# A change to a kernel

A Trainium2 kernel in raw Bass. Each change is traced through the code before it is run; then its result is given, and at the end why.

## The inputs

From the reference program:

~~~python
kernel_name = 'mk_adj_resnorm_d1_adj_512_ba9077'
_drawn_inputs = setup_inputs
def setup_inputs(seed: int = 0):
    np.random.seed(seed)
    _w = jnp.asarray
    def _rec_inputs():
        import jax
        import jax.numpy as jnp
        _gk = jax.random.key(seed)
        x = 7.22e-05 + 1 * jax.random.normal(jax.random.fold_in(_gk, 1), (128, 64, 512), jnp.float32)
        _a = jax.random.bernoulli(jax.random.fold_in(_gk, 2), 0.125, (64, 64))
        _a = jnp.logical_or(_a, jnp.swapaxes(_a, -1, -2))
        _a = jnp.logical_or(_a, jnp.eye(64, dtype=bool))
        adj = _a.astype(jnp.int32)
        return x, adj
    x, adj = _rec_inputs()
    def _L0_gnn_setup():
        import jax, jax.numpy as jnp
        import numpy as np
        LEAKY_ALPHA = 0.01
        NEG_INF = -1000000000.0
        LN_EPS = 1e-05
        def _gat_heads(x, adj, W, a):
            O = W.shape[-1]
            Wh = jnp.einsum('bnf,hfo->bhno', x, W)
            f1 = jnp.einsum('bhno,ho->bhn', Wh, a[:, :O])
            f2 = jnp.einsum('bhno,ho->bhn', Wh, a[:, O:])
            e = f1[:, :, :, None] + f2[:, :, None, :]
            e = jnp.where(e > 0, e, LEAKY_ALPHA * e)
            e = jnp.where(adj[None, None] > 0, e, NEG_INF)
            attn = jax.nn.softmax(e, axis=-1)
            return jnp.einsum('bhnm,bhmo->bhno', attn, Wh)
        key = jax.random.key(seed)
        ks = jax.random.split(key, 10)
        B, N, F_in, F_hid, H, F_out, D_ff = (8, 2048, 512, 512, 4, 512, 512)
        s = 0.05
        return {'enc_inputs': jax.random.normal(ks[0], (B, N, F_in), jnp.float32), 'adj': jax.random.randint(ks[1], (N, N), 0, 2, jnp.int32), 'W_heads': jax.random.normal(ks[2], (H, F_in, F_hid), jnp.float32) * s, 'a_heads': jax.random.normal(ks[3], (H, 2 * F_hid), jnp.float32) * s, 'W_out': jax.random.normal(ks[4], (H * F_hid, F_out), jnp.float32) * s, 'a_out': jax.random.normal(ks[5], (2 * F_out,), jnp.float32) * s, 'w1': jax.random.normal(ks[6], (F_out, D_ff), jnp.float32) * s, 'b1': jnp.zeros((D_ff,), jnp.float32), 'w2': jax.random.normal(ks[7], (D_ff, F_out), jnp.float32) * s, 'b2': jnp.zeros((F_out,), jnp.float32), 'ln_gamma': jnp.ones((F_out,), jnp.float32), 'ln_beta': jnp.zeros((F_out,), jnp.float32)}
    _L0_gnn_all = _L0_gnn_setup()
    _L0_gnn_in = {k: v for k, v in _L0_gnn_all.items() if k in ('W_heads', 'a_heads', 'W_out', 'a_out', 'w1', 'b1', 'w2', 'b2', 'ln_gamma', 'ln_beta', )}
    del _L0_gnn_all
    return {
        "x": x,
        "adj": adj,
        "L0_gnn_W_heads": _L0_gnn_in["W_heads"],
        "L0_gnn_a_heads": _L0_gnn_in["a_heads"],
        "L0_gnn_W_out": _L0_gnn_in["W_out"],
        "L0_gnn_a_out": _L0_gnn_in["a_out"],
        "L0_gnn_w1": _L0_gnn_in["w1"],
        "L0_gnn_b1": _L0_gnn_in["b1"],
        "L0_gnn_w2": _L0_gnn_in["w2"],
        "L0_gnn_b2": _L0_gnn_in["b2"],
        "L0_gnn_ln_gamma": _L0_gnn_in["ln_gamma"],
        "L0_gnn_ln_beta": _L0_gnn_in["ln_beta"],
    }
def setup_inputs(seed=0):
    import zlib
    import numpy as np
    out = dict(_drawn_inputs(seed))
    spreads = {'L0_gnn_b1': (0.0, 0.1),
     'L0_gnn_b2': (0.0, 0.1),
     'L0_gnn_ln_gamma': (1.0, 0.2),
     'L0_gnn_ln_beta': (0.0, 0.1)}
    factors = {}
    for name, (base, spread) in spreads.items():
        noise = np.random.default_rng([zlib.crc32(name.encode()), seed]).standard_normal(out[name].shape)
        drawn = base * np.exp(spread * noise) if base else spread * noise
        out[name] = jnp.asarray(drawn.astype(out[name].dtype))
    for name, factor in factors.items():
        out[name] = (out[name] * factor).astype(out[name].dtype)
    return out
~~~

## The kernel

This version passes the check below. Parts that the changes do not touch are left out, as marked.

~~~python
from contextlib import ExitStack
import numpy as np
def build(nc, x, x_t, adj, w_heads, w_heads_t, a_heads, w_out, a_out, w1, b1, w2, b2, gamma, beta, mid, out):
    import concourse.bass as bass
    from concourse import mybir
    F32, F32R = mybir.dt.float32, mybir.dt.float32r
    ALU, ACT = mybir.AluOpType, mybir.ActivationFunctionType
    AX = mybir.AxisListType.X
    P = 128
    N = adj.shape[0]
    NH, F, O = w_heads.shape
    FT = F // P
    OT = O // P
    CB = 4
    CP = CB // 2
    T = CB * N
    CHUNKS = x.shape[0] // T
    TILES = NH * OT
    GQ = FT * CP
    LAG = 3
    RING = LAG + 1
    ALPHA = 0.01
    MASKED, OPEN = -1.0e9, 3.0e38
    DT = w1.shape[1] // P
    EPS = 1e-5
    x_v = x.rearrange("(a p) f -> p a f", p=P)
    mid_v = mid.rearrange("(a p) f -> p a f", p=P)
    assert w1.shape == (O, DT * P) and w2.shape == (DT * P, F) and DT == FT and O == F
    assert CB == NH and 2 * N == P and T == 256 and F == 512 and O == 512 and CHUNKS % 2 == 0 and CHUNKS > 4
    with ExitStack() as ctx:
        def sb(name, shape, dt=F32):
            return ctx.enter_context(nc.sbuf_tensor(name, shape, dt))
        def sem(name):
            return ctx.enter_context(nc.semaphore(name))
        with nc.sbuf_tensor("wh_raw", [P, NH, FT, O], F32) as wh_raw, \
                nc.sbuf_tensor("wo_raw", [P, TILES, O], F32) as wo_raw:
            pass
        with nc.sbuf_tensor("below_wt", [P, NH, FT, O], F32), \
                nc.sbuf_tensor("wt_raw", [P, NH, OT, F], F32) as wt_raw:
            pass
        with ExitStack() as feed_forward:
            def sb_ff(name, shape, dt=F32):
                return feed_forward.enter_context(nc.sbuf_tensor(name, shape, dt))
            with nc.sbuf_tensor("w1_raw", [P, FT, DT * P], F32) as w1_raw, \
                    nc.sbuf_tensor("w2_raw", [P, DT, F], F32) as w2_raw:
# ... lines 46 to 62 left out
        wh_hi = sb("wh_hi", [P, NH, FT, O], F32R)
        x_split = sb("x_split", [P, CB, F], F32R)
        attn_t_hi = sb("attn_t_hi", [P, CP, NH, P], F32R)
        attn_t_lo = sb("attn_t_lo", [P, CP, NH, P], F32R)
# ... lines 67 to 69 left out
        with nc.sbuf_tensor("diag", [P, 2, CP, NH, N], F32R) as diag:
            pass
        with nc.sbuf_tensor("x_t_lo", [P, CP, FT, P], F32R) as x_t_lo:
            pass
        attn = sb("attn", [P, 2, CP, NH, N])
        with nc.sbuf_tensor("x_first", [P, CB, F], F32) as x_first, \
                nc.sbuf_tensor("a_cols", [P, NH, OT, 2 * NH], F32) as a_cols, \
                nc.sbuf_tensor("u_rows", [P, F], F32) as u_rows, \
                nc.sbuf_tensor("x_t_first", [P, FT, CP, P], F32R) as x_t_first:
            pass
        g_hi = sb("g_hi", [P, NH, FT, T], F32R)
        g_lo = sb("g_lo", [P, NH, FT, T], F32R)
        with nc.sbuf_tensor("f_buf", [P, CP, P], F32) as f_buf:
# ... lines 83 to 85 left out
        with nc.sbuf_tensor("h_full", [P, RING, T], F32) as h_full:
# ... lines 87 to 94 left out
        with nc.sbuf_tensor("x_t_hi_rest", [P, FT // 2, CP, P], F32R) as x_t_hi_rest:
# ... lines 96 to 109 left out
        inv_std = sb("inv_std", [P, 2, CP])
        eps = sb("eps", [P, 1])
        ident = sb("ident", [P, P])
        u_then_batch = sb("u_then_batch", [P, FT * 4 * NH + P], F32R)
        node_ident = sb("node_ident", [P, N])
        with nc.sbuf_tensor("adj_i", [P, N], mybir.dt.int32) as adj_i:
            pass
        limit = sb("limit", [P, N])
        def bank(name):
            return ctx.enter_context(nc.psum_tensor(name, [P, 512], F32))
        t_ps = [[bank(f"t_ps{k}{p}") for p in range(CP)] for k in range(2)]
        h_ps = [bank(f"h_ps{k}") for k in range(2)]
        x_ps = [bank(f"x_ps{k}") for k in range(2)]
        g_banks = h_ps + x_ps
        u_rows_ps, u_ps = t_ps[0]
        ot_ps, hid_ps, y_ps = x_ps[0], h_ps, t_ps[CHUNKS % 2]
        adj_in, a_row_in = sem("adj_in"), sem("a_row_in")
        a_cols_in, x_first_in = sem("a_cols_in"), sem("x_first_in")
        wt_in = [sem(f"wt_in{h}") for h in range(NH)]
        wh_in = [sem(f"wh_in{h}") for h in range(NH)]
        wo_in = [sem(f"wo_in{k}") for k in range(2)]
        x_in, x_t_in, mid_out = sem("x_in"), sem("x_t_in"), sem("mid_out")
        const_step, const_done, limit_done = sem("const_step"), sem("const_done"), sem("limit_done")
        wh_hi_done, wh_lo_done = sem("wh_hi_done"), sem("wh_lo_done")
        u_hi_done = sem("u_hi_done")
        folded, u_rows_done, u_ps_done, u_done = sem("folded"), sem("u_rows_done"), sem("u_ps_done"), sem("u_done")
        wo_hi_done, wo_lo_done = sem("wo_hi_done"), sem("wo_lo_done")
        x_hi_done, x_lo_done = sem("x_hi_done"), sem("x_lo_done")
        f2_step = sem("f2_step")
        logits_ps, logits_sb = sem("logits_ps"), sem("logits_sb")
        x_t_hi_done, x_t_lo_done, logits_mm, f_rows_done = (
            sem("x_t_hi_done"), sem("x_t_lo_done"), sem("logits_mm"), sem("f_rows_done"))
        diag_done, spread_ps, scores_done, exps_done = (
            sem("diag_done"), sem("spread_ps"), sem("scores_done"), sem("exps_done"))
        attn_done, attn_t_ps, attn_t_hi_done, attn_t_lo_done = (
            sem("attn_done"), sem("attn_t_ps"), sem("attn_t_hi_done"), sem("attn_t_lo_done"))
        front_step, half_step = sem("front_step"), sem("half_step")
        diag0_done, spread0_ps, scores0_done, exps0_done = (
            sem("diag0_done"), sem("spread0_ps"), sem("scores0_done"), sem("exps0_done"))
        attn0_done, attn0_t_ps, attn0_t_hi_done, attn0_t_lo_done = (
            sem("attn0_done"), sem("attn0_t_ps"), sem("attn0_t_hi_done"), sem("attn0_t_lo_done"))
        g_ps, g_hi_done, g_lo_done = sem("g_ps"), sem("g_hi_done"), sem("g_lo_done")
        h_ps_done, h_exp, h_min, h_elu, h_hi_done, h_lo_done, t_done = (
# ... lines 153 to 185 left out
        HALF = TILES // 2
        HEAD_TILES = NH * FT
        wo_tiles = lambda v: (14, 15) if v == 15 else (v - 1,) if v >= 1 else ()
        both_halves = (slice(0, N), slice(N, P))
        attn_t_of = lambda s, to, e: s[to, :, :, :].rearrange("p a (g e) n -> p e (a g) n", e=2)[:, e, :, :]
# ... lines 191 to 195 left out
        def after(eng, what, count):
            if not isinstance(count, int) or count > 0:
                eng.wait_ge(what, count)
        LAST = CHUNKS - 1
        LAYERS_TILES, LAYERS_PAIRS = CHUNKS * TILES, CHUNKS * CP
# ... lines 201 to 206 left out
        def chunks(eng, iteration):
            iteration(0, 0, first=True, last=False)
            iteration(1, 1, first=False, last=False)
            with eng.Fori(1, CHUNKS // 2 - 1, 1) as i:
                iteration(i * 2, 0, first=False, last=False)
                iteration(i * 2 + 1, 1, first=False, last=False)
            iteration(CHUNKS - 2, 0, first=False, last=False)
            iteration(CHUNKS - 1, 1, first=False, last=True)
        @block.sync
        def _(sp):
            for half in range(2):
                sp.dma_start(adj_i[half * N:(half + 1) * N, :], adj).then_inc(adj_in, 16)
            def load_wo(k):
                part = slice(k * HALF, (k + 1) * HALF)
                sp.dma_start(wo_raw[:, part, :], w_out.rearrange("(v p) o -> p v o", p=P)[:, part, :])\
                    .then_inc(wo_in[k], 16)
            def load_x(c, b):
                sp.wait_ge(x_lo_done, c * CB + b)
                for half in range(2):
                    sp.dma_start(x_dup[half * N:(half + 1) * N, :],
                                 x[bass.ts(c * CB + b, N), :]).then_inc(x_in, 16)
            def load_x_t(c, p):
                if p == 0:
                    after(sp, attn_t_ps, c)
                sp.dma_start(attn_flat[:, p * F:(p + 1) * F], x_t[bass.ts(c * CP + p, P), :])\
                    .then_inc(x_t_in, 16)
            def both_x_t(c):
                for p in range(CP):
                    load_x_t(c, p)
            def tail(c, p):
                sp.wait_ge(o_elu, c * CP + p + 1)
                sp.dma_start(mid[bass.ts(c * CP + p, P), :], o_buf[:, :]).then_inc(mid_out, 16)
            def iteration(c, par, first, last):
                if first:
                    both_x_t(1)
                if not last:
                    for b in range(CB):
                        load_x(c + 1, b)
                if last:
                    sp.wait_ge(g_ps, CHUNKS * GQ)
                    load_o(0, 0)
                    load_o(1, 1)
                    sp.wait_ge(h_ps_done, LAST * TILES + 2 * OT)
                    sp.dma_start(w1_raw[:, :, :], w1.rearrange("(a p) d -> p a d", p=P)).then_inc(w_in, 16)
                    sp.dma_start(w2_raw[:, :, :], w2.rearrange("(a p) f -> p a f", p=P)).then_inc(w_in, 16)
                if not first:
                    tail(c - 1, 0)
                if has_second(c):
                    both_x_t(c + 2)
                if not first:
                    tail(c - 1, 1)
            def load_o(c, par):
                after(sp, ot_ps_done, (c - 1) * CP)
                after(sp, ob_done, (c - 1) * CP)
                sp.wait_ge(mid_out, (c + 1) * CP * 16)
                sp.dma_start(o_in[:, par, :, :], mid_v[:, bass.ds(c * CP, CP), :]).then_inc(o_load[par], 16)
            def load_x_again(c, par):
                after(sp, xb_done, (c - 1) * CP)
                sp.dma_start(x_again[:, par, :, :], x_v[:, bass.ds(c * CP, CP), :]).then_inc(x_load[par], 16)
            def save(c):
                for p in range(CP):
                    sp.wait_ge(res_done, c * CP + p + 1)
                    sp.dma_start(out[bass.ts(c * CP + p, P), :], res[:, p, :]).then_inc(store[p], 16)
            def ff_iteration(c, par, first, last):
                if not last and not first:
                    load_o(c + 1, 1 - par)
                    load_x_again(c + 1, 1 - par)
                if isinstance(c, int) and c == 1:
                    tail(LAST, 0)
                    tail(LAST, 1)
                if not first:
                    save(c - 1)
            def load_head(h):
                sp.dma_start(wh_raw[:, h, :, :], w_heads[h].rearrange("(a p) o -> p a o", p=P))\
                    .then_inc(wh_in[h], 16)
            sp.dma_start(a_cols[:, :, :, :].rearrange("p h a j -> p (h a j)"), a_heads).then_inc(a_cols_in, 16)
            for h in range(NH):
                sp.dma_start(wt_raw[:, h, :, :], w_heads_t[h].rearrange("(a p) f -> p a f", p=P))\
                    .then_inc(wt_in[h], 16)
                if h == 0:
                    for p in range(CP):
                        load_x_t(0, p)
            for half in range(2):
                sp.dma_start(x_first[half * N:(half + 1) * N, :, :],
                             x[0:CB * N, :].rearrange("(b n) f -> n b f", n=N)).then_inc(x_first_in, 16)
            for h in range(NH):
                load_head(h)
            sp.wait_ge(folded, 1)
            for k in range(2):
                load_wo(k)
            sp.dma_start(a_row[:, :, :].rearrange("p a o -> p (a o)"),
                         a_out[0:1, :].partition_broadcast(P)).then_inc(a_row_in, 16)
            sp.dma_start(b1_col[:, :], b1).then_inc(row_in, 16)
            chunks(sp, iteration)
            sp.wait_ge(h_ps_done, LAYERS_TILES)
            for to, row in ((b2_row, b2), (gamma_row, gamma), (beta_row, beta)):
                sp.dma_start(to[:, :], row.partition_broadcast(P)).then_inc(row_in, 16)
            load_x_again(0, 0)
# ... lines 305 to 310 left out
        def _(pe):
            mm, transpose = nc.tensor.matmul, nc.tensor.transpose
            def logits_rows(c):
                pe.wait_ge(x_t_lo_done, (c + 1) * 2)
                after(pe, g_lo_done, c * GQ - 1)
                for ft in range(FT):
                    parts = u_then_batch[:, ft * 4 * NH:ft * 4 * NH + P]
                    mm(x_ps[0][:, 0:T], parts, x_t_his(c, ft // 2)[:, ft % 2, :, :], start=ft == 0, stop=False)
                    last = mm(x_ps[0][:, 0:T], parts, x_t_lo[:, :, ft, :], start=False, stop=ft == FT - 1)
                last.then_inc(logits_mm, 1)
            def logits_of(c):
                pe.wait_ge(f_rows_done, c + 1)
                for p in range(CP):
                    part = slice(p * P, (p + 1) * P)
                    last = transpose(x_ps[0][:, T:2 * T][:, part], f_rows[:, part], ident[:, :])
                last.then_inc(logits_ps, 1)
            def spread(c):
                pe.wait_ge(diag_done, (c + 1) * 2)
                for k in range(2):
                    last = mm(x_ps[0][:, :], same_batch, diag[:, k, :, :, :].rearrange("p a h n -> p (a h n)"),
                              start=k == 0, stop=k == 1)
                last.then_inc(spread_ps, 1)
            def transpose_attn(c):
                pe.wait_ge(attn_done, c + 1)
                for p in range(CP):
                    for g in range(NH // 2):
                        k = p * NH // 2 + g
                        last = transpose(x_ps[0][:, k * P:(k + 1) * P], two_heads[:, p, g, :], ident[:, :])
                last.then_inc(attn_t_ps, 1)
            def spread_half(p):
                pe.wait_ge(of_half(p, diag0_done, diag_done), 2)
                for k in range(2):
                    last = mm(x_ps[p][:, p * T:(p + 1) * T], same_batch,
                              diag[:, k, p, :, :].rearrange("q h n -> q (h n)"), start=k == 0, stop=k == 1)
                last.then_inc(of_half(p, spread0_ps, spread_ps), 1)
            def transpose_half(p):
                pe.wait_ge(of_half(p, attn0_done, attn_done), 1)
                for g in range(NH // 2):
                    k = p * NH // 2 + g
                    last = transpose(x_ps[p][:, k * P:(k + 1) * P], two_heads[:, p, g, :], ident[:, :])
                last.then_inc(of_half(p, attn0_t_ps, attn_t_ps), 1)
            def gather(c, q):
                ft, p = g_turn(c, q)
                if first_of(c) and q == 0:
                    pe.wait_ge(attn0_t_lo_done, 2)
                    pe.wait_ge(x_lo_done, CB)
                elif q == (FT if first_of(c) else 0):
                    pe.wait_ge(attn_t_lo_done, c * 2 + 2)
                    pe.wait_ge(x_lo_done, (c + 1) * CB)
                if q < 2:
                    after(pe, h_elu, c * TILES - 1 + q)
                elif q == 3:
                    after(pe, o_elu, (c - 1) * CP)
                if q > 3:
                    pe.wait_ge(g_lo_done, c * GQ + q - 3)
                for b in range(2):
                    to = g_bank(c, q)[:, b * T:(b + 1) * T]
                    xb = x_split[:, 2 * p + b, ft * P:(ft + 1) * P]
                    mm(to, xb, attn_t_hi[:, p, :, b * N:(b + 1) * N], start=True, stop=False)
                    last = mm(to, xb, attn_t_lo[:, p, :, b * N:(b + 1) * N], start=False, stop=True)
                last.then_inc(g_ps, 1)
            def head(c, v):
                h, ot = v // OT, v % OT
                after(pe, h_elu, c * TILES + v - 1)
                to = h_ps[v % 2][:, 0:T]
                if v == 1:
                    pe.wait_ge(g_lo_done, (c + 1) * GQ)
                for ft in range(FT):
                    if v == 0:
                        pe.wait_ge(g_lo_done, c * GQ + (FT + ft + 1 if first_of(c) else max((ft + 1) * CP, 5)))
                    w_hi = wh_hi[:, h, ft, ot * P:(ot + 1) * P]
                    w_lo = wh_lo[:, h, ft, ot * P:(ot + 1) * P]
                    mm(to, w_hi, g_hi[:, h, ft, :], start=ft == 0, stop=False)
                    mm(to, w_hi, g_lo[:, h, ft, :], start=False, stop=False)
                    last = mm(to, w_lo, g_hi[:, h, ft, :], start=False, stop=ft == FT - 1)
                last.then_inc(h_ps_done, 1)
            def add_out(c, par, v, first=False):
# ... lines 388 to 392 left out
                for p in range(CP):
                    hh, hl = (s[:, v % RING, p * P:(p + 1) * P] for s in (h_hi, h_lo))
                    to = t_ps[par][p][:, :]
                    mm(to, hh, wo_hi[:, v, :], start=v == 0, stop=False)
                    mm(to, hh, wo_lo[:, v, :], start=False, stop=False)
                    last = mm(to, hl, wo_hi[:, v, :], start=False, stop=v == TILES - 1)
                last.then_inc(t_done, 1)
            def spread2(c, in_loop):
                pe.wait_ge(diag2_done, c + 1)
                if in_loop:
                    pe.wait_ge(g_lo_done, (c + 2) * GQ)
                else:
                    after(pe, o_elu, c * CP)
                mm(x_ps[1][:, 0:P], same_batch.bitcast(F32), attn2[:, :, :], start=True, stop=True)\
                    .then_inc(spread2_ps, 1)
            def transpose_attn2(c):
                pe.wait_ge(attn2_done, c + 1)
                for p in range(CP):
                    last = transpose(x_ps[1][:, p * P:(p + 1) * P], attn2_bd[:, p, :], ident[:, :])
                last.then_inc(attn2_t_ps, 1)
            def attend2(c, p):
# ... lines 414 to 420 left out
                mm(to, attn2_t_hi[:, p, :], t_lo[:, :], start=False, stop=False)
                mm(to, attn2_t_lo[:, p, :], t_hi[:, :], start=False, stop=True).then_inc(o_ps, 1)
            def iteration(c, par, first, last):
                second = isinstance(c, int) and c == 1
# ... lines 425 to 430 left out
                for v in range(TILES):
                    if first and v % OT == 0:
                        pe.wait_ge(wh_lo_done, FT * (v // OT + 1))
                    head(c, v)
                    if v >= LAG:
                        add_out(c, par, v - LAG, first)
                    if not first:
# ... lines 438 to 443 left out
                        if v == 13:
                            attend2(c - 1, 1)
                    if not last:
                        if v == (4 if first else 1):
                            logits_rows(c + 1)
                        if v == (5 if first else 3):
                            logits_of(c + 1)
                        if v == (8 if first else 6):
                            spread(c + 1)
                        if v == 12:
                            transpose_attn(c + 1)
            def transpose_o(c, par, turn, p):
                if p == 0:
                    pe.wait_ge(o_load[par], turn * 16)
                after(pe, ot_lo_done, c * CP + p)
                for ft in range(FT):
                    last = transpose(ot_ps[:, ft * P:(ft + 1) * P], o_in[:, par, p, ft * P:(ft + 1) * P],
                                     ident[:, :])
                last.then_inc(ot_ps_done, 1)
            def hidden(c, dt):
# ... lines 464 to 467 left out
                for ft in range(FT):
                    a, b = (w[:, ft, dt * P:(dt + 1) * P] for w in (w1_hi, w1_lo))
                    mm(to, a, ot_hi[:, ft, :], start=ft == 0, stop=False)
                    mm(to, a, ot_lo[:, ft, :], start=False, stop=False)
                    end = mm(to, b, ot_hi[:, ft, :], start=False, stop=ft == FT - 1)
                end.then_inc(hid_ps_done, 1)
            def result(c, p):
                after(pe, y_done, (c - 1) * CP + p + 1)
                if first_of(c):
                    pe.wait_ge(t_lo_done, LAST * CP)
                for dt in range(DT):
                    if p == 0:
                        pe.wait_ge(hid_lo_done, c * DT + dt + 1)
                    a, b = (s[:, dt, p * P:(p + 1) * P] for s in (hid_hi, hid_lo))
                    to = y_ps[p][:, :]
                    mm(to, a, w2_hi[:, dt, :], start=dt == 0, stop=False)
                    mm(to, a, w2_lo[:, dt, :], start=False, stop=False)
                    end = mm(to, b, w2_hi[:, dt, :], start=False, stop=dt == DT - 1)
                end.then_inc(y_ps_done, 1)
            def ff_iteration(c, par, last, next_turn):
                zeroth, second = first_of(c), isinstance(c, int) and c == 1
                if second:
                    attend2(LAST, 0)
                for dt in range(DT):
                    if zeroth and dt == 3:
                        spread2(LAST, False)
                    if second and dt == 2:
                        attend2(LAST, 1)
                    hidden(c, dt)
                for p in range(CP):
                    if zeroth and p == 1:
                        transpose_attn2(LAST)
                    if not last:
                        transpose_o(c + 1, 1 - par, next_turn, p)
                    result(c, p)
            pe.wait_ge(a_cols_in, 16)
            for h in range(NH):
                pe.wait_ge(wt_in[h], 16)
                for ot in range(OT):
                    last = mm(u_rows_ps[0:2 * NH, :], a_cols[:, h, ot, :], wt_raw[:, h, ot, :],
                              start=h == 0 and ot == 0, stop=h == NH - 1 and ot == OT - 1)
            last.then_inc(folded, 1)
            pe.wait_ge(const_done, 1)
            pe.wait_ge(u_rows_done, 1)
            for ft in range(FT):
                last = transpose(u_ps[:, ft * 2 * NH:(ft + 1) * 2 * NH], u_rows[0:2 * NH, ft * P:(ft + 1) * P],
                                 ident[0:2 * NH, 0:2 * NH])
            last.then_inc(u_ps_done, 1)
            pe.wait_ge(u_done, 1)
            logits_rows(0)
            logits_of(0)
            for p in range(CP):
                spread_half(p)
            for p in range(CP):
                transpose_half(p)
            chunks(pe, iteration)
            for v in range(TILES - LAG, TILES):
                add_out(LAST, LAST % 2, v)
# ... lines 526 to 534 left out
            ff_iteration(CHUNKS - 2, 0, False, CHUNKS // 2)
            ff_iteration(LAST, 1, True, None)
        @block.scalar
        def _(act):
            copy, exp = ACT.Copy, ACT.Exp
            def g_round(c, q):
                ft, p = g_turn(c, q)
                if q == 0:
                    after(act, h_ps_done, c * TILES)
                act.wait_ge(g_ps, c * GQ + q + 1)
                to = g_hi[:, :, ft, p * P:(p + 1) * P].rearrange("p h (b n) -> p b h n", b=2)
                act.activation(to, g_bank(c, q)[:, :].rearrange("p (b h n) -> p b h n", b=2, h=NH), copy)\
                    .then_inc(g_hi_done, 1)
            def x_round(c, b):
                act.wait_ge(x_in, (c * CB + b + 1 - CB) * 32)
                if b == 0:
                    act.wait_ge(g_ps, c * GQ)
                act.activation(x_split[:, b, :], x_dup[:, :], copy).then_inc(x_hi_done, 1)
            def x_t_round(c):
                act.wait_ge(x_t_in, (c + 1) * CP * 16)
                act.wait_ge(logits_ps, c)
                act.activation(x_t_hi[:, :, :, :], x_t_raw[:, 0:2, :, :], copy).then_inc(x_t_hi_done, 1)
                after(act, o_ps, (c - 2) * CP)
                act.activation(x_t_hi_rest[:, :, :, :], x_t_raw[:, 2:4, :, :], copy).then_inc(x_t_hi_done, 1)
            def f_rows_out(c):
                act.wait_ge(logits_mm, c + 1)
                act.activation(f_rows, x_ps[0][:, 0:T], copy).then_inc(f_rows_done, 1)
            def exps(c):
                act.wait_ge(scores_done, c + 1)
                act.activation(scores_g, scores_g, exp).then_inc(exps_done, 1)
            def attn_t_round(c, e):
                act.wait_ge(attn_t_ps, c + 1)
                after(act, g_ps, c * GQ)
                for to in both_halves:
                    last = act.activation(attn_t_of(attn_t_hi, to, e), attn_t_from(e), copy)
                last.then_inc(attn_t_hi_done, 1)
            def exps_half(p):
                act.wait_ge(of_half(p, scores0_done, scores_done), 1)
                act.activation(scores_of(p), scores_of(p), exp).then_inc(of_half(p, exps0_done, exps_done), 1)
            def half_t_round(p, e):
                act.wait_ge(of_half(p, attn0_t_ps, attn_t_ps), 1)
                for to in both_halves:
                    last = act.activation(half_t_of(attn_t_hi, to, e, p), half_t_from(e, p), copy)
                last.then_inc(of_half(p, attn0_t_hi_done, attn_t_hi_done), 1)
            def exps2(c):
                act.wait_ge(scores2_done, c + 1)
                act.activation(attn2[:, :, :], attn2[:, :, :], exp).then_inc(exps2_done, 1)
            def attn2_t_round(c):
                act.wait_ge(attn2_t_ps, c + 1)
                after(act, o_ps, c * CP)
                act.activation(attn2_t_hi[:, :, :].rearrange("p a n -> p (a n)"), x_ps[1][:, 0:CP * P], copy)\
                    .then_inc(attn2_t_hi_done, 1)
            def t_round(c, par, p):
                if p == 0:
                    act.wait_ge(t_done, (c + 1) * TILES)
                after(act, o_ps, c * CP + p)
                act.activation(t_hi[:, :], t_ps[par][p][:, :], copy).then_inc(t_hi_done, 1)
            def out_exp(c, p):
                act.wait_ge(o_ps, c * CP + p + 1)
                act.wait_ge(logits2_done, c + 1)
                after(act, mid_out, (c * CP + p) * 16)
                act.activation(o_buf[:, :], x_ps[1][:, :], exp).then_inc(o_exp, 1)
            def head_round(i):
                h, ft = i // FT, i % FT
                act.wait_ge(wh_in[h], 16)
                act.activation(wh_hi[:, h, ft, :], wh_raw[:, h, ft, :], copy).then_inc(wh_hi_done, 1)
            def iteration(c, par, first, last):
                for q in range(GQ):
                    g_round(c, q)
                for v in range(TILES):
                    act.wait_ge(h_ps_done, c * TILES + v + 1)
                    after(act, t_done, c * TILES + v - LAG)
                    act.activation(h_full[:, v % RING, :], h_ps[v % 2][:, 0:T], exp).then_inc(h_exp, 1)
                    if first:
                        for k in wo_tiles(v):
                            wo_round(k)
                    if not last and v == (5 if first else 2):
                        f_rows_out(c + 1)
                    if not first:
                        if v == 2:
                            act.wait_ge(logits2_done, c)
                            t_round(c - 1, 1 - par, 0)
                        if v == 5:
                            exps2(c - 1)
                        if v == 9:
                            attn2_t_round(c - 1)
                        if v == 11:
                            t_round(c - 1, 1 - par, 1)
                            out_exp(c - 1, 0)
                        if v == 14:
                            out_exp(c - 1, 1)
                    if not last:
                        if v in (1, 4, 7, 10):
                            x_round(c + 1, v // 3)
                        if first and v == 1:
                            x_t_round(1)
                        if v == (10 if first else 9):
                            exps(c + 1)
                        if v == 13:
                            attn_t_round(c + 1, 0)
                        if v == 14:
                            attn_t_round(c + 1, 1)
                        if v == 15 and has_second(c):
                            x_t_round(c + 2)
                    elif v >= TILES - FT:
                        weights_round(v - (TILES - FT))
                    act.wait_ge(h_elu, c * TILES + v + 1)
                    act.activation(h_hi[:, v % RING, :], h_full[:, v % RING, :], copy).then_inc(h_hi_done, 1)
            def weights_round(ft):
                act.wait_ge(w_in, 32)
                act.activation(w1_hi[:, ft, :], w1_raw[:, ft, :], copy).then_inc(w_hi_done, 1)
                act.activation(w2_hi[:, ft, :], w2_raw[:, ft, :], copy).then_inc(w_hi_done, 1)
            def ot_round(c, p):
                act.wait_ge(ot_ps_done, c * CP + p + 1)
                after(act, hid_ps_done, c * DT)
                act.activation(ot_hi[:, :, p * P:(p + 1) * P],
                               ot_ps[:, :].rearrange("p (f n) -> p f n", f=FT), copy).then_inc(ot_hi_done, 1)
            def deviation(c, k, ready, done):
                act.wait_ge(ready, (c + 1) * CP)
                act.activation(std[:, k, :], moments[:, k, :, 1], ACT.Sqrt, bias=eps[:, :]).then_inc(done, 1)
            def ff_iteration(c, par, first, last):
                second = isinstance(c, int) and c == 1
                if second:
                    out_exp(LAST, 0)
                    t_round(LAST, LAST % 2, 1)
                for dt in range(DT):
                    if dt == 2:
                        if second:
                            out_exp(LAST, 1)
                        if not first:
                            deviation(c - 1, 0, mean_done, std_done)
                    act.wait_ge(hid_ps_done, c * DT + dt + 1)
# ... lines 667 to 673 left out
                if first:
                    exps2(LAST)
                if not last:
                    ot_round(c + 1, 0)
                if first:
                    attn2_t_round(LAST)
                    t_round(LAST, LAST % 2, 0)
                else:
                    deviation(c - 1, 1, mean2_done, std2_done)
                if not last:
                    ot_round(c + 1, 1)
            def wo_round(k):
                act.wait_ge(wo_in[k // HALF], 16)
                act.activation(wo_hi[:, k, :], wo_raw[:, k, :], copy).then_inc(wo_hi_done, 1)
            act.wait_ge(x_t_in, CP * 16)
            for k in range(2):
                act.activation(x_t_first[:, 2 * k:2 * k + 2, :, :], x_t_raw[:, 2 * k:2 * k + 2, :, :], copy)\
                    .then_inc(x_t_hi_done, 1)
            act.wait_ge(x_first_in, 32)
            for b in range(CB):
                act.activation(x_split[:, b, :], x_first[:, b, :], copy).then_inc(x_hi_done, 1)
            f_rows_out(0)
            for i in range(9):
                head_round(i)
            exps_half(0)
            for i in range(9, 11):
                head_round(i)
            exps_half(1)
            for i in range(11, 14):
                head_round(i)
            for p in range(CP):
                for e in range(2):
                    half_t_round(p, e)
            for i in range(14, HEAD_TILES):
                head_round(i)
            chunks(act, iteration)
            for p in range(CP):
                ot_round(0, p)
            act.wait_ge(row_in, 64)
            act.wait_ge(eps_done, 1)
            chunks(act, ff_iteration)
            deviation(LAST, 0, mean_done, std_done)
            deviation(LAST, 1, mean2_done, std2_done)
        @block.vector
        def _(dve):
            tt, ts, stt = nc.vector.tensor_tensor, nc.vector.tensor_scalar, nc.vector.scalar_tensor_tensor
            def x_t_rest(c, ks=(0, 1)):
                for k in ks:
                    dve.wait_ge(x_t_hi_done, c * 2 + k + 1)
                    tt(x_t_lo[:, :, 2 * k:2 * k + 2, :].rearrange("p a f n -> p f a n"),
                       x_t_raw[:, 2 * k:2 * k + 2, :, :], x_t_his(c, k).bitcast(F32), ALU.subtract)\
                        .then_inc(x_t_lo_done, 1)
# ... lines 726 to 737 left out
            def raw_scores(c):
                dve.wait_ge(spread_ps, c + 1)
                dve.wait_ge(logits_sb, c + 1)
                spread_view = x_ps[0][:, :].rearrange("p (a h n) -> p a h n", a=CP, h=NH)
                f1 = logits[:, :, 0:NH].unsqueeze(3).to_broadcast([P, CP, NH, N])
                tt(attn[:, 0, :, :, :], spread_view, f1, ALU.add).then_inc(front_step, 1)
            def leaky(c):
                dve.wait_ge(front_step, c * 6 + 1)
                stt(scores_g, scores_g, ALPHA, scores_g, ALU.mult, ALU.max).then_inc(front_step, 1)
            def masked(c):
                dve.wait_ge(front_step, c * 6 + 2)
                tt(scores_g, scores_g, limit[:, :].unsqueeze(1).to_broadcast([P, CP * NH, N]), ALU.min)\
                    .then_inc(front_step, 1)
            def highest(c):
                dve.wait_ge(front_step, c * 6 + 3)
                nc.vector.tensor_reduce(row_max[:, :], scores_g, AX, ALU.max).then_inc(front_step, 1)
            def below_highest(c):
                dve.wait_ge(front_step, c * 6 + 4)
                tt(scores_g, scores_g, row_max[:, :].unsqueeze(2).to_broadcast([P, CP * NH, N]), ALU.subtract)\
                    .then_inc(scores_done, 1)
            def scores(c):
                raw_scores(c)
                leaky(c)
                masked(c)
                highest(c)
                below_highest(c)
            def sums_of(c):
                dve.wait_ge(exps_done, c + 1)
                nc.vector.tensor_reduce(row_sum[:, :], scores_g, AX, ALU.add).then_inc(front_step, 1)
                dve.wait_ge(front_step, c * 6 + 5)
                nc.vector.reciprocal(row_inv[:, :], row_sum[:, :]).then_inc(front_step, 1)
            def softmaxed(c):
                dve.wait_ge(front_step, c * 6 + 6)
                inv = row_inv[:, :].unsqueeze(2).to_broadcast([P, CP * NH, N])
                tt(scores_g, scores_g, inv, ALU.mult).then_inc(attn_done, 1)
            def diagonal_half(p):
                for k, part in enumerate((f2_hi, f2_lo)):
                    tt(diag[:, k, p, :, :], part[:, p, :].unsqueeze(2).to_broadcast([P, NH, N]),
                       node_ident[:, :].unsqueeze(1).to_broadcast([P, NH, N]), ALU.mult)\
                        .then_inc(of_half(p, diag0_done, diag_done), 1)
# ... lines 778 to 792 left out
            def normalise_half(p):
# ... lines 794 to 800 left out
                tt(sc, sc, inv.unsqueeze(2).to_broadcast([P, NH, N]), ALU.mult)\
                    .then_inc(of_half(p, attn0_done, attn_done), 1)
            def half_t_rest(p, e):
                dve.wait_ge(of_half(p, attn0_t_hi_done, attn_t_hi_done), e + 1)
                for to in both_halves:
                    last = tt(half_t_of(attn_t_lo, to, e, p), half_t_from(e, p),
                              half_t_of(attn_t_hi, to, e, p).bitcast(F32), ALU.subtract)
                last.then_inc(of_half(p, attn0_t_lo_done, attn_t_lo_done), 1)
            def normalise(c):
                sums_of(c)
                softmaxed(c)
            def attn_t_rest(c, e):
                dve.wait_ge(attn_t_hi_done, c * 2 + e + 1)
                for to in both_halves:
                    last = tt(attn_t_of(attn_t_lo, to, e), attn_t_from(e),
                              attn_t_of(attn_t_hi, to, e).bitcast(F32), ALU.subtract)
                last.then_inc(attn_t_lo_done, 1)
            def g_rest(c, q):
                ft, p = g_turn(c, q)
                dve.wait_ge(g_hi_done, c * GQ + q + 1)
                hi, lo = (s[:, :, ft, p * P:(p + 1) * P].rearrange("p h (b n) -> p b h n", b=2)
                          for s in (g_hi, g_lo))
                tt(lo, g_bank(c, q)[:, :].rearrange("p (b h n) -> p b h n", b=2, h=NH), hi.bitcast(F32),
                   ALU.subtract).then_inc(g_lo_done, 1)
# ... lines 825 to 867 left out
            def attn2_t_rest(c):
                dve.wait_ge(attn2_t_hi_done, c + 1)
                hi, lo = (s[:, :, :].rearrange("p a n -> p (a n)") for s in (attn2_t_hi, attn2_t_lo))
                tt(lo, x_ps[1][:, 0:CP * P], hi.bitcast(F32), ALU.subtract).then_inc(attn2_t_lo_done, 1)
            def t_rest(c, par, p):
                dve.wait_ge(t_hi_done, c * CP + p + 1)
                tt(t_lo[:, :], t_ps[par][p][:, :], t_hi[:, :].bitcast(F32), ALU.subtract)\
                    .then_inc(t_lo_done, 1)
            def out_elu(c, p):
                dve.wait_ge(o_exp, c * CP + p + 1)
                ts(o_buf[:, :], o_buf[:, :], 1.0, -1.0, ALU.min, ALU.add).then_inc(o_min, 1)
                dve.wait_ge(o_min, c * CP + p + 1)
                tt(o_buf[:, :], x_ps[1][:, :], o_buf[:, :], ALU.max).then_inc(o_elu, 1)
            def wo_rest(k):
                dve.wait_ge(wo_hi_done, k + 1)
                tt(wo_lo[:, k, :], wo_raw[:, k, :], wo_hi[:, k, :].bitcast(F32), ALU.subtract).then_inc(wo_lo_done, 1)
# ... lines 884 to 937 left out
            def weights_rest(ft):
                for k, (raw, hi, lo) in enumerate(((w1_raw, w1_hi, w1_lo), (w2_raw, w2_hi, w2_lo))):
                    dve.wait_ge(w_hi_done, 2 * ft + k + 1)
                    tt(lo[:, ft, :], raw[:, ft, :], hi[:, ft, :].bitcast(F32), ALU.subtract).then_inc(w_lo_done, 1)
            def ot_rest(c, p):
                dve.wait_ge(ot_hi_done, c * CP + p + 1)
                hi, lo = (s[:, :, p * P:(p + 1) * P] for s in (ot_hi, ot_lo))
                tt(lo, ot_ps[:, :].rearrange("p (f n) -> p f n", f=FT), hi.bitcast(F32), ALU.subtract)\
                    .then_inc(ot_lo_done, 1)
# ... lines 947 to 954 left out
            def inverse(c, k, done):
                dve.wait_ge(done, c + 1)
                nc.vector.reciprocal(inv_std[:, k, :], std[:, k, :]).then_inc(inv_done[k], 1)
                dve.wait_ge(inv_done[k], c + 1)
# ... lines 959 to 1003 left out
            dve.wait_ge(limit_done, 2)
            dve.wait_ge(const_done, 1)
            nc.vector.memset(attn2_bd[:, :, :], 0.0)
            x_t_rest(0)
# ... lines 1008 to 1035 left out
        def _(pool):
            tt = nc.gpsimd.tensor_tensor
            def x_rest(c, b):
                n = c * CB + b
                pool.wait_ge(x_hi_done, n + 1)
                rest = x_split[N:P, b, :]
                tt(rest, x_dup[N:P, :], rest.bitcast(F32), ALU.subtract).then_inc(x_lo_done, 1)
                pool.wait_ge(x_lo_done, n + 1)
            def diagonal(c):
                pool.wait_ge(logits_sb, c + 1)
                pool.wait_ge(logits_ps, c + 1)
                for k, part in enumerate((f2_hi, f2_lo)):
                    tt(diag[:, k, :, :, :], part.unsqueeze(3).to_broadcast([P, CP, NH, N]),
                       node_ident[:, :].unsqueeze(1).unsqueeze(1).to_broadcast([P, CP, NH, N]), ALU.mult)\
                        .then_inc(diag_done, 1)
            def diagonal2(c):
                pool.wait_ge(logits2_done, c + 1)
                after(pool, attn2_done, c)
                tt(attn2[:, :, :], logits2[:, 1, :].unsqueeze(2).to_broadcast([P, CP, N]),
                   node_ident[:, :].unsqueeze(1).to_broadcast([P, CP, N]), ALU.mult).then_inc(diag2_done, 1)
            def head_rest(i):
                h, ft = i // FT, i % FT
                pool.wait_ge(wh_hi_done, i + 1)
                tt(wh_lo[:, h, ft, :], wh_raw[:, h, ft, :], wh_hi[:, h, ft, :].bitcast(F32), ALU.subtract)\
                    .then_inc(wh_lo_done, 1)
            def iteration(c, par, first, last):
                for v in range(TILES):
                    pool.wait_ge(h_hi_done, c * TILES + v + 1)
                    tt(h_lo[:, v % RING, :], h_full[:, v % RING, :], h_hi[:, v % RING, :].bitcast(F32), ALU.subtract)\
                        .then_inc(h_lo_done, 1)
                    if first and v < 2 * FT:
                        head_rest(2 * FT + v)
                    if v == 1 and not first:
                        diagonal2(c - 1)
                    if not last:
                        if v in (2, 5, 8, 11):
                            pool.wait_ge(h_lo_done, c * TILES + v + 1)
                            if first:
                                pool.wait_ge(wh_lo_done, min(2 * FT + v + 1, HEAD_TILES))
                            x_rest(c + 1, v // 3)
                        if v == (6 if first else 4):
                            diagonal(c + 1)
            def sums(c, par, turn):
                for p in range(CP):
                    n = c * CP + p
                    pool.wait_ge(o_load[par], turn * 16)
                    after(pool, y_done, n - CP + 1)
                    tt(ob[:, p, :], o_in[:, par, p, :], b2_row[:, :], ALU.add).then_inc(ob_done, 1)
                    pool.wait_ge(x_load[par], turn * 16)
                    after(pool, z_done, n - CP + 1)
                    tt(xb[:, p, :], x_again[:, par, p, :], beta_row[:, :], ALU.add).then_inc(xb_done, 1)
            def ff_iteration(c, par, turn):
                for dt in range(DT):
                    pool.wait_ge(hid_hi_done, c * DT + dt + 1)
                    after(pool, y_ps_done, c * CP)
                    tt(hid_lo[:, dt, :], hid[:, dt % 2, :], hid_hi[:, dt, :].bitcast(F32), ALU.subtract)\
                        .then_inc(hid_lo_done, 1)
                    if first_of(c) and dt == 0:
                        diagonal2(LAST)
                sums(c, par, turn)
            in_batch = attn2_bd[:, 0, :]
            nc.gpsimd.memset(in_batch, 0.0).then_inc(const_step, 1)
            nc.gpsimd.memset(ident[:, :], 0.0).then_inc(const_step, 1)
            pool.wait_ge(const_step, 2)
            nc.gpsimd.memset(in_batch[0:N, 0:N], 1.0).then_inc(const_step, 1)
            pool.wait_ge(const_step, 3)
            nc.gpsimd.memset(in_batch[N:P, N:P], 1.0).then_inc(const_step, 1)
            pool.wait_ge(const_step, 4)
            tt(same_batch, in_batch, in_batch, ALU.mult).then_inc(const_step, 1)
            nc.gpsimd.affine_select(out=ident[:, :], in_=ident[:, :], compare_op=ALU.not_equal, fill=1.0,
                                    base=0, pattern=[[-1, P]], channel_multiplier=1)\
                .then_inc(const_step, 1)
            pool.wait_ge(const_step, 6)
            tt(node_ident[:, :], ident[:, 0:N], ident[:, N:P], ALU.add).then_inc(const_done, 1)
            pool.wait_ge(const_done, 1)
            for b in range(CB):
                pool.wait_ge(x_hi_done, b + 1)
                rest = x_split[N:P, b, :]
                tt(rest, x_first[N:P, b, :], rest.bitcast(F32), ALU.subtract).then_inc(x_lo_done, 1)
            pool.wait_ge(x_lo_done, CB)
            pool.wait_ge(attn_done, 1)
            for i in range(2 * FT):
                head_rest(i)
            chunks(pool, iteration)
            pool.wait_ge(t_done, LAYERS_TILES)
            pool.wait_ge(row_in, 64)
            ff_iteration(0, 0, 1)
            ff_iteration(1, 1, 1)
            with pool.Fori(1, CHUNKS // 2 - 1, 1) as i:
                ff_iteration(i * 2, 0, i + 1)
                ff_iteration(i * 2 + 1, 1, i + 1)
            ff_iteration(CHUNKS - 2, 0, CHUNKS // 2)
            ff_iteration(LAST, 1, CHUNKS // 2)
_INS = ["x", "x_t", "adj", "w_heads", "w_heads_t", "a_heads", "w_out", "a_out", "w1", "b1", "w2", "b2", "gamma", "beta"]
def kernel(**inputs):
    import concourse.bacc as bacc
# ... lines 1132 to 1142 left out
    arrays = {
        "x": x, "x_t": x_t, "adj": a["adj"], "w_heads": a["W_heads"],
        "w_heads_t": a["W_heads"].transpose(0, 2, 1), "a_heads": a_cols.reshape(128, -1),
        "w_out": a["W_out"], "a_out": a["a_out"].reshape(1, -1), "w1": a["w1"],
        "b1": a["b1"].reshape(-1, 128).T, "w2": a["w2"], "b2": a["b2"].reshape(1, -1),
# ... lines 1148 to 1151 left out
    args = [nc.dram_tensor(f"in_{k}", arrays[f"in_{k}"].shape, mybir.dt.from_np(arrays[f"in_{k}"].dtype),
                           kind="ExternalInput").ap() for k in _INS]
    mid = nc.dram_tensor("mid", x.shape, mybir.dt.float32, kind="Internal").ap()
    out = nc.dram_tensor("out", x.shape, mybir.dt.float32, kind="ExternalOutput").ap()
# ... lines 1156 to 1159 left out
~~~

## The check

Each version is built for the chip and then run in the instruction-level simulator with its race detector on. The run must end, and the outputs must be finite and agree with the reference within bounds. A version can fail by a data race, a semaphore race, a deadlock, NaN or inf, wrong values, a read of memory that it has not written, or a refusal by the build. The simulator fills memory that was never written with NaN and refuses most reads of bytes that still belong to an earlier tile. The race detector takes semaphore waits and drains, with what follows from them, as order. Queue order serves between TensorE's matmuls and transposes, except in the row-tile case below; on another engine it does not order a compute instruction's write after an earlier compute instruction's read, whatever the distance. It also counts as data races, when nothing orders them, two engines on one PSUM bank and 32-partition quadrant, reads included; two matmuls from different row tiles of one tiling mode into one bank and quadrant; and two Pool instructions in which different Q7 cores both read or both write the same 16 partitions, the cores being counted from each operand's start partition. A wait on an engine's compute instruction covers its earlier compute instructions. Most reads of SBUF or PSUM bytes last written under another tensor's name are refused, padding included.

## Change 1, to the kernel above

~~~diff
--- before.py
+++ after.py
@@ -18,6 +18,8 @@
     TILES = NH * OT
     GQ = FT * CP
     LAG = 3
+    WT_PARTS = (4, 2, 2, 2)
+    WARM = 8
     RING = LAG + 1
     ALPHA = 0.01
     MASKED, OPEN = -1.0e9, 3.0e38
@@ -125,7 +127,7 @@
         ot_ps, hid_ps, y_ps = x_ps[0], h_ps, t_ps[CHUNKS % 2]
         adj_in, a_row_in = sem("adj_in"), sem("a_row_in")
         a_cols_in, x_first_in = sem("a_cols_in"), sem("x_first_in")
-        wt_in = [sem(f"wt_in{h}") for h in range(NH)]
+        wt_in = [[sem(f"wt_in{h}_{k}") for k in range(WT_PARTS[h])] for h in range(NH)]
         wh_in = [sem(f"wh_in{h}") for h in range(NH)]
         wo_in = [sem(f"wo_in{k}") for k in range(2)]
         x_in, x_t_in, mid_out = sem("x_in"), sem("x_t_in"), sem("mid_out")
@@ -281,9 +283,11 @@
                     .then_inc(wh_in[h], 16)
             sp.dma_start(a_cols[:, :, :, :].rearrange("p h a j -> p (h a j)"), a_heads).then_inc(a_cols_in, 16)
             for h in range(NH):
-                sp.dma_start(wt_raw[:, h, :, :], w_heads_t[h].rearrange("(a p) f -> p a f", p=P))\
-                    .then_inc(wt_in[h], 16)
-                if h == 0:
+                for k in range(WT_PARTS[h]):
+                    part = slice(k * OT // WT_PARTS[h], (k + 1) * OT // WT_PARTS[h])
+                    sp.dma_start(wt_raw[:, h, part, :], w_heads_t[h].rearrange("(a p) f -> p a f", p=P)[:, part, :])\
+                        .then_inc(wt_in[h][k], 16)
+                if h == 1:
                     for p in range(CP):
                         load_x_t(0, p)
             for half in range(2):
@@ -353,7 +357,7 @@
                 ft, p = g_turn(c, q)
                 if first_of(c) and q == 0:
                     pe.wait_ge(attn0_t_lo_done, 2)
-                    pe.wait_ge(x_lo_done, CB)
+                    pe.wait_ge(x_lo_done, 2)
                 elif q == (FT if first_of(c) else 0):
                     pe.wait_ge(attn_t_lo_done, c * 2 + 2)
                     pe.wait_ge(x_lo_done, (c + 1) * CB)
@@ -500,10 +504,14 @@
                     if not last:
                         transpose_o(c + 1, 1 - par, next_turn, p)
                     result(c, p)
+            pe.wait_ge(const_done, 1)
+            for _ in range(WARM):
+                mm(t_ps[1][0][:, 0:P], ident[:, :], ident[:, :], start=True, stop=True)
             pe.wait_ge(a_cols_in, 16)
             for h in range(NH):
-                pe.wait_ge(wt_in[h], 16)
                 for ot in range(OT):
+                    if ot % (OT // WT_PARTS[h]) == 0:
+                        pe.wait_ge(wt_in[h][ot * WT_PARTS[h] // OT], 16)
                     last = mm(u_rows_ps[0:2 * NH, :], a_cols[:, h, ot, :], wt_raw[:, h, ot, :],
                               start=h == 0 and ot == 0, stop=h == NH - 1 and ot == OT - 1)
             last.then_inc(folded, 1)
@@ -608,8 +616,11 @@
                     if first:
                         for k in wo_tiles(v):
                             wo_round(k)
-                    if not last and v == (5 if first else 2):
+                    if not first and not last and v == 2:
                         f_rows_out(c + 1)
+                    if first and v in (0, 2, 3):
+                        for i in ((12, 13) if v == 0 else (12 + v,)):
+                            head_round(i)
                     if not first:
                         if v == 2:
                             act.wait_ge(logits2_done, c)
@@ -640,6 +651,8 @@
                         weights_round(v - (TILES - FT))
                     act.wait_ge(h_elu, c * TILES + v + 1)
                     act.activation(h_hi[:, v % RING, :], h_full[:, v % RING, :], copy).then_inc(h_hi_done, 1)
+                    if first and v == 4:
+                        f_rows_out(c + 1)
             def weights_round(ft):
                 act.wait_ge(w_in, 32)
                 act.activation(w1_hi[:, ft, :], w1_raw[:, ft, :], copy).then_inc(w_hi_done, 1)
@@ -689,22 +702,22 @@
             for k in range(2):
                 act.activation(x_t_first[:, 2 * k:2 * k + 2, :, :], x_t_raw[:, 2 * k:2 * k + 2, :, :], copy)\
                     .then_inc(x_t_hi_done, 1)
+            f_rows_out(0)
             act.wait_ge(x_first_in, 32)
             for b in range(CB):
                 act.activation(x_split[:, b, :], x_first[:, b, :], copy).then_inc(x_hi_done, 1)
-            f_rows_out(0)
-            for i in range(9):
+            for i in range(6):
                 head_round(i)
             exps_half(0)
-            for i in range(9, 11):
+            for i in range(6, 8):
                 head_round(i)
             exps_half(1)
-            for i in range(11, 14):
+            for i in range(8, 10):
                 head_round(i)
             for p in range(CP):
                 for e in range(2):
                     half_t_round(p, e)
-            for i in range(14, HEAD_TILES):
+            for i in range(10, 12):
                 head_round(i)
             chunks(act, iteration)
             for p in range(CP):
@@ -1110,6 +1123,8 @@
             pool.wait_ge(const_done, 1)
             for b in range(CB):
                 pool.wait_ge(x_hi_done, b + 1)
+                if b == 2:
+                    pool.wait_ge(attn0_done, 1)
                 rest = x_split[N:P, b, :]
                 tt(rest, x_first[N:P, b, :], rest.bitcast(F32), ALU.subtract).then_inc(x_lo_done, 1)
             pool.wait_ge(x_lo_done, CB)
~~~

### Trace

1. Hunks in order.
   a. `WT_PARTS = (4, 2, 2, 2)` and `WARM = 8` are added.
   b. `wt_in` becomes a list of lists: 4+2+2+2 = 10 semaphores instead of 4.
   c. The `wt_raw` loads are split by `part`, and `load_x_t(0, p)` moves from after head 0 to after head 1.
   d. `gather` at chunk 0, q = 0 waits `x_lo_done` 2 instead of `CB` (4).
   e. Eight warming matmuls into `t_ps[1][0]` follow `const_done`, and the fold waits per part.
   f. Chunk 0 `f_rows_out(1)` moves to after the v = 4 `h_hi` write. `head_round` 12..15 move into v = 0, 2, 3.
   g. In the Scalar prologue `f_rows_out(0)` comes earlier, and head rounds 0..11 are spread differently.
   h. Pool waits `attn0_done` 1 before b = 2 of the first x rest.

2. Weight parts. With OT = 4 and h = 0 the slices are 0:1, 1:2, 2:3, 3:4. The reader waits `wt_in[0][ot*4//4]`, one per ot. For h = 1..3 the slices are 0:2 and 2:4, and the waits fall at ot = 0 (index 0) and ot = 2 (index 1). Each semaphore receives one DMA and is waited at 16, so no two DMAs share a count. The Trainium skill, in its DMA page, says only the full 16 means that all data landed, and 16 is what is waited. Every `wt_raw` block is covered before its matmul. Six more semaphores are a small growth.

3. Warming matmuls. Operands are `ident[:, :]` in F32, written by Pool before `const_done`. Pool's chain needs no other engine before `const_done`, so waiting there cannot cycle. The output is 128 columns of `t_ps[1][0]`. `u_rows_ps, u_ps = t_ps[0]` are other banks. The first later use of `t_ps[1][0]` is chunk 0's `gather` at q = 2, with `start=True` on the same engine. The warm data is never read, and TensorE queue order serves for the overwrite. The old `const_done` wait stays and is redundant.

4. Does moving `f_rows_out(0)` ahead of the x_split rounds stall? It needs `logits_mm` 1, hence `x_t_lo_done` 2 (DVE, after the two `x_t_hi_done` increments already issued) and `u_done`. The fold needs weight DMAs that SP issues without waiting on Scalar. `x_t` for chunk 0 is now queued after head 1's parts, with no wait for p = 0 because `after(sp, attn_t_ps, 0)` is skipped. Printed Scalar code has no part in the u chain, and part of DVE's prologue is left out. Nothing printed cycles.

5. Head rounds. Order on Scalar: 0..5, exps_half(0), 6..7, exps_half(1), 8..9, the half_t rounds, 10..11, then chunk 0: v = 0 does 12 and 13, v = 2 does 14, v = 3 does 15. The order stays ascending, so `wh_hi_done` i+1 still names round i. Pool does rests 0..7 after `attn_done` 1; rounds 0..7 are issued before exps_half(1), on which `attn_done` depends. In chunk 0 Pool does rest 8+v at v = 0..7. Rest 12 at v = 4 needs `wh_hi_done` 13, done at v = 0; rest 15 at v = 7 needs 16, done at v = 3. PE waits `wh_lo_done` 4, 8, 12, 16 at v = 0, 4, 8, 12. Rest 11 falls at v = 3 and rest 15 at v = 7, each before the head that needs it. No cycle.

6. `f_rows_out(1)` after `h_hi` of v = 4. It waits `logits_mm` 2. PE issues `logits_rows(1)` after head(4) and add_out(1), before head(5). Could its `x_t_lo_done` 4 depend on exp(5)? Head(5) stands behind `logits_rows(1)` on PE, so the unchanged PE order already excluded that. `add_out(0, ..., 1)` needs products of tile 1, earlier than v = 4. `logits_of(1)` at v = 5 waits `f_rows_done` 2, supplied before exp(5). Scalar's new position therefore does not block what it waits for. The placement of `f_rows` is in lines left out, so an alias there cannot be judged.

7. Gather threshold: data. `g_turn` is left out. The q == FT branch waits `attn_t_lo_done` 2 and `x_lo_done` 4, while q = 0 waits only `attn0_t_lo_done` 2 and `x_lo_done` 2, so q = 0..3 are the p = 0 turns. They read `x_split[:, 0]` and `x_split[:, 1]`. Pool's rests run b = 0, 1 first, each after `x_hi_done` b+1. Value 2 covers exactly those operands.

8. Gather threshold: what else hung on the value 4? Pool's rests also read `x_first[N:P, b, :]`. `x_first` is allocated in a `with` that ends in `pass`, and the next lines are `g_hi = sb("g_hi", [P, NH, FT, T], F32R)` and `g_lo`. The freed bytes go to `g_hi`. Relative to that base, `x_first` is 4·512·4 = 8192 bytes, with b = 2 at 4096..6143 and b = 3 at 6144..8191. `g_hi` is 4·4·256·4 = 16384 bytes, with head h at h·4096 and ft at +1024·ft. The passing file uses this same form for other overlays.

9. Who writes `g_hi` first? Scalar's `g_round(0, 0)` waits `g_ps` 1 and writes `g_hi[:, :, ft, p*P:(p+1)*P]` for all heads. With ft = 0, p = 0 and h = 1 that is bytes 4096..4607, inside `x_first` b = 2. With ft = 1 it is 5120..5631, again b = 2; with ft = 2 it is 6144..6655, inside b = 3. All 128 partitions are written, and Pool reads partitions 64..127.

10. Is Pool's b = 2 read ordered before that write? Before the change, `g_ps` 1 followed `x_lo_done` 4, hence all four reads. Now `g_ps` 1 follows only `x_lo_done` 2 and `attn0_t_lo_done` 2. Pool's b = 2 rest waits `attn0_done` 1, which gives it a start no earlier than that point but no end. The same `attn0_done` feeds the PE transpose that leads to gather. The two chains fork there.

11. Any other join? Scalar before `g_round(0, 0)` waits `attn0_t_ps` and `attn_t_ps` in the half_t rounds, fed by PE and DVE, and its head rounds wait only DMA semaphores. PE's spread and transpose halves wait `diag0_done`, `diag_done`, `attn0_done` and `attn_done`, all incremented by DVE's half routines. Pool's rests signal only `x_lo_done`. SP waits it at 4 for `load_x(1, 0)`, which no chunk 0 q = 0 step needs. The printed DVE half routines do not wait on `x_lo_done`; `normalise_half` and the DVE prologue are partly left out, and only a wait hidden there could restore the order. The Trainium skill's overview calls engines parallel unless a semaphore stands between them. The write after read is thus open for b = 2 and b = 3.

12. Does the q == FT wait help? It holds only gather 4, after g_rounds 0..3 may already have written. It does not order the early writes.

13. Weighing. The split loads, warming matmuls, head rounds and moved `f_rows_out` close on printed lines. The lowered gather wait keeps its operands safe but drops the only printed guard between Pool's reads of `x_first` b = 2, 3 and Scalar's writes of `g_hi` on the same bytes. A detector that counts waits as order will report this whatever the actual timing. If the write also came first in time, Pool's read would meet bytes written under another name, a later and timing-dependent form of the same fault. The forecast is a data race.

Verdict before the run: it fails with a data race (chance of passing: 6 in 100).

### Result

The version failed with a data race.

~~~text
RaceCondition: Single-core race (core 0)
WRITE(g_hi) without proper synchronization with prior op READ(x_first) which is Pool instruction #15, but this WRITE is only synchronized with Pool instructions through #14.
Prior Instruction I-6716 :  PL TensorTensor wait:S[attn0_done]>=1 out=[dt.float32r@x_split_set+132096:[[2048, 64], [1, 512]]] in=[dt.float32@x_first_set+132096:[[2048, 64], [1, 512]], dt.float32@x_split_set+132096:[[2048, 64], [1, 512]]] op=AluOpType.subtract  update:S[x_lo_done]++1
Current Instruction I-3785 : ACT Activation wait:S[g_ps]>=1 out=[dt.float32r@g_hi_set:[[4096, 128], [64, 2], [1024, 4], [1, 64]]] in=[dt.float32@h_ps0_set:[[512, 128], [1, 512]], 0, 1, 0] func=ActivationFunctionType.Copy  update:S[g_hi_done]++1
~~~

## Trying a fix

Steps 8 to 11 found it: Pool #15 is the b = 2 rest, since 64·2048 + 2·512 = 132096, and the Scalar write is `g_round(0, 0)`. Scalar must wait `x_lo_done` 4 before it; waiting there keeps the PE's earlier gather start.

~~~diff
--- before.py
+++ after.py
@@ -720,4 +720,5 @@
             for i in range(10, 12):
                 head_round(i)
+            act.wait_ge(x_lo_done, CB)
             chunks(act, iteration)
             for p in range(CP):
~~~

The wait orders all four Pool reads of `x_first` before every `g_hi` write, and `g_lo` follows through `g_hi_done`. Pool's rests need only `x_hi_done` and `attn0_done`, both fed by work Scalar issued earlier, so no cycle appears. Increment 5 follows `h_hi_done`, hence the wait. The main risk is a second fault in left-out overlays, such as the place of `f_rows` or the weight buffers beside the moved head rounds. Chance of passing: 87 in 100.

The patched version passed the check.

The run confirms that a Scalar wait for `x_lo_done` 4 cures the race and brings neither a deadlock nor a semaphore race; the patched version was not run on a chip. The lowered gather wait stays, so the first gathers may still start before Pool's last two rests. What is given up is the overlap of Scalar's first `g_round` with those rests. Raising the wait in `gather` would also order the write, but would take back that line of the change.

## Why change 1 failed

The rule that decides it, from the check and the message, is that semaphore waits and drains, with what follows from them, order one engine against another. The Trainium skill's overview page agrees: engines run in parallel unless a semaphore stands between them. Before the change the wait in `gather` for all four rests protected the reused bytes through `g_ps`. A chip could therefore be harmed: an early write would corrupt the low halves of `x_split`. Not run.

The trace in hindsight. The forecast was right. Steps 8 to 10 decided it, and they hold.

Step 7 inferred `g_turn` from the waits; the message shows a write at ft = 0, p = 0, as inferred. Steps 4, 6 and 11 noted left-out lines. The result settles step 11's doubt: no hidden DVE wait ordered the b = 2 read. The patched version passed with the remaining hunks in place, including Pool's `attn0_done` wait and the lowered gather wait, so for the check they neither deadlock nor race together with the added wait.

To carry over. When a wait is lowered to just the operands its own instruction reads, check which later writers relied on the higher count transitively, especially writers of buffers laid over the bytes that the counted instructions still read.
